# A change to a kernel

A Trainium2 kernel in raw Bass. Each change is traced through the code before it is run; then its result is given, and at the end why.

## The inputs

From the reference program:

~~~python
kernel_name = 'mk_adaln_ffn_d2_seqx_r8_70a462'
~~~

The reference program's inputs, by name, type and shape:

~~~text
x: float32 [128, 32, 256]
itok_B_1_198: int32 [128]
itok_Bx257_0_4111: int32 [128, 257]
itok_B_37_3939: int32 [128]
L0_cond_weights: float32 [200, 32, 32]
L0_ffn_gate_weight: float32 [8, 256]
L0_ffn_gate_lora_A: float32 [16, 256]
L0_ffn_gate_lora_B: float32 [8, 16]
L0_ffn_gate_up_proj: float32 [8, 256, 256]
L0_ffn_down_proj: float32 [8, 128, 256]
L0_ffn_gup_lora_A: float32 [8, 16, 256]
L0_ffn_gup_lora_B: float32 [8, 256, 16]
L0_ffn_down_lora_A: float32 [8, 16, 128]
L0_ffn_down_lora_B: float32 [8, 256, 16]
L1_cond_Wq: float32 [256, 256]
L1_cond_Wk: float32 [128, 256]
L1_cond_Wv: float32 [128, 256]
L1_cond_Wo: float32 [256, 256]
L1_cond_q_norm_scale: float32 [32]
L1_cond_k_norm_scale: float32 [32]
L1_cond_k_blocks: float32 [4112, 4, 16, 32]
L1_cond_v_blocks: float32 [4112, 4, 16, 32]
L1_ffn_w_router: float32 [2, 256]
L1_ffn_w_fc: float32 [2, 1024, 256]
L1_ffn_w_proj: float32 [2, 256, 1024]
~~~

## The kernel

This version passes the check below. Parts that the changes do not touch are left out, as marked.

~~~python
from contextlib import ExitStack
import numpy as np
import concourse.bass as bass
from concourse import mybir
from concourse.alu_op_type import AluOpType as ALU
F32 = mybir.dt.float32
I32 = mybir.dt.int32
ACT = mybir.ActivationFunctionType
AX = mybir.AxisListType
P = 128
B, T, D = 128, 32, 256
NT = B * T // P
BT = P // T
E0, I0, R0 = 8, 128, 16
E1, H1 = 2, 1024
N0 = (2 * B * T + E0 * (P - 1)) // P + 1
N1 = (B * T + E1 * (P - 1)) // P
H, G, HD = 8, 4, 32
KW = G * HD
BLK, NBLK, NPHYS = 16, 257, 4112
WIN = 128
NR = 11
NE = 3
QR = 4
KR = (WIN + T + QR - 1) // QR + 1
NK = QR * KR
OFF = WIN + QR - 2
KP = 64 + KR
RING = 8
KV_LAG = 10
NG = B // 8
NH = H + G
RW = D + 2
QK = NH * HD
SCALE = 256.0 ** -0.5
EPS = 1e-6
BIG = 65536.0
TWO_PI = 2 * np.pi
# ... lines 39 to 41 left out
def constants():
    at, cols, n = {}, [], 0
    p = np.arange(P)
    def put(name, a):
        nonlocal n
        a = np.broadcast_to(np.asarray(a, np.float32), (P, np.shape(a)[-1]))
        at[name] = (n, n + a.shape[1])
        cols.append(a)
        n += a.shape[1]
# ... lines 51 to 63 left out
    put("quad", np.tile(np.arange(QR), NR)[None, :])
# ... lines 65 to 71 left out
class Chain:
    def __init__(self, eng, sem):
        self.eng, self.sem, self.base, self.n = eng, sem, 0, 0
    def mark(self, ins):
        self.n += 1
        ins.then_inc(self.sem, 1)
    def join(self):
        self.eng.wait_ge(self.sem, self.base + self.n)
    def link(self, ins):
        self.mark(ins)
        self.join()
    def enter(self, k, per_round):
        self.start = self.base + self.n
        self.base, self.n, self.per_round = self.start + k * per_round, 0, per_round
    def leave(self, rounds):
        assert self.n == self.per_round, (self.n, self.per_round)
        self.base, self.n = self.start + rounds * self.per_round, 0
class Step:
    def __init__(self, s, r, q, n, unroll, full):
        self.s, self.r, self.q, self.n, self.unroll, self.full = s, r, q, n, unroll, full
    def has(self, off):
        return self.full or 0 <= self.s + off < self.n
    def slot(self, off=0):
        return (self.q + off) % self.unroll
    def turn(self, off=0):
        return self.r + (self.q + off) // self.unroll
def skewed(eng, n, unroll, lead, lag, chain=None, per_round=0):
    rounds = (n - lead - lag) // unroll
    for s in range(-lead, lag):
        yield Step(s, s // unroll, s % unroll, n, unroll, False)
    with eng.Fori(0, rounds) as k:
        if chain:
            chain.enter(k, per_round)
        for u in range(lag, lag + unroll):
            yield Step(k * unroll + u, k + u // unroll, u % unroll, n, unroll, True)
        if chain:
            chain.leave(rounds)
    for s in range(lag + rounds * unroll, n + lag):
        yield Step(s, s // unroll, s % unroll, n, unroll, False)
def unrolled(n, unroll, lead, lag):
    for s in range(-lead, n + lag):
        yield Step(s, s // unroll, s % unroll, n, unroll, False)
def wait(eng, sem, value):
    if isinstance(value, int):
        if value <= 0:
            return
    else:
        assert value.min_val >= 1, value.min_val
    eng.wait_ge(sem, value)
def col(ap, i, n=1):
    return ap[:, bass.ds(i, n)]
def build(nc, at, x, kv_lens, table, cond, consts, cond_w, gate_t, gate_a, gate_bt, gup, down, gup_a, gup_bt,
          down_a, down_bt, wqkv, wo, norm_scale, cache, router1, fc, proj, out):
    with ExitStack() as ctx:
        def sb(name, shape, dt=F32):
            return ctx.enter_context(nc.sbuf_tensor(name, shape, dt))
        def dram(name, shape, dt=F32):
            return nc.dram_tensor(name, shape, dt, kind="Internal").ap()
        def sem(name):
            return ctx.enter_context(nc.semaphore(name))
        def sems(name, n):
            return [sem(f"{name}{i}") for i in range(n)]
        bank = [ctx.enter_context(nc.psum_tensor(f"bank{i}", [P, 512], F32)) for i in range(8)]
# ... lines 135 to 139 left out
        slots1 = dram("slots1_in", [N1 * P, RW])
# ... lines 141 to 144 left out
        experts = sb("experts", [P, 8192])
        kvring = sb("kvring", [P, 8192])
        work = sb("work", [P, 10240])
# ... lines 148 to 173 left out
        te0 = sb("te0", [P, 80], I32)
        te1 = sb("te1", [P, 80], I32)
        def c(name):
            a, b = at[name]
            return cst[:, a:b]
        ident = c("ident")
        s_const, s_int, s_lora, s_exp0, s_w, s_exp1 = (sem(n) for n in (
            "const_in", "ints_in", "lora_in", "experts0_in", "weights_in", "experts1_in"))
        s_cond = sem("conditions_in")
        s_cwg, s_cww, s_zero, s_zw, s_zw1 = (sem(n) for n in (
            "condw_gathered", "condw_written", "zeroed", "zeros0_written", "zeros1_written"))
        s_dv, s_ac = sem("dve_chain"), sem("act_chain")
        s_diag, s_er, s_cmp, s_cnt, s_turn, s_turned, s_idx = (sem(n) for n in (
            "diag_ready", "entry_rows_ready", "entry_compare_ready", "later_writers_counted", "turn_ready",
            "turned", "indices_ready"))
        s_blk, s_gate, s_gatec, s_ang, s_rope = (sem(n) for n in (
            "entry_blocks_ready", "gate_delta_ready", "gate_folded", "angles_ready", "rope_ready"))
        s_stg, s_stw = sem("block_staged"), sem("blocks_copied")
        s_fold, s_folded = sem("lora_product_ready"), sem("lora_folded")
        block = ctx.enter_context(nc.Block())
        xt = [work[:, k * 256:k * 256 + 256] for k in range(4)]
        bd = kvring[:, 0:NT * P]
        yt = [work[:, 1536 + k * 256:1792 + k * 256] for k in range(4)]
        scratch = work[:, 2560:10240]
        s1_in = sems("x_and_condw_in", 4)
        s1_bd, s1_bd0, s1_yt, s1_y, s1_ytc, s1_yc, s1_lg, s1_lgc = (sem(n) for n in (
            "blockdiag_in", "blockdiag_zeroed", "y_turned_ready", "y_ready", "y_turned_copied", "y_copied", "logits_ready", "logits_copied"))
        s_oh, s_rank, s_slot, s_m, s_me = (sem(n) for n in (
            "onehot_ready", "ranks_ready", "slots_ready", "margin_ready", "margin_exp_ready"))
        s_sc0, s_sc1 = sem("rows_scattered0"), sem("rows_scattered1")
        xs = [work[:, k * 256:k * 256 + 256] for k in range(4)]
        xst = [work[:, 1024 + k * 256:1280 + k * 256] for k in range(2)]
# ... lines 206 to 208 left out
        os_ = [work[:, 2304 + k * 256:2560 + k * 256] for k in range(4)]
        s2_in, s2_out = sems("slot_tile_in", 4), sems("slot_tile_stored", 4)
        s2_t, s2_tc, s2_g, s2_sg, s2_a, s2_ta, s2_tac, s2_d, s2_dc = (sem("l0_" + n) for n in (
            "turned", "turned_copied", "gate_up", "silu", "hidden", "hidden_turned", "hidden_turned_copied",
            "down", "down_copied"))
        gbank = [bank[2], bank[3], bank[6], bank[7]]
# ... lines 215 to 222 left out
        ms, sd, rinv = ([work[:, 9216 + k * 32 + j * 16:9228 + k * 32 + j * 16] for j in range(2)] for k in range(3))
        s3_og, s3_x, s3_st, s3_sc = sems("experts_out_in", 4), sems("x_in", 4), sems("x1_stored", 4), sems("kv_scattered", 4)
        s3_c, s3_t, s3_tc, s3_q, s3_sq, s3_v, s3_ms, s3_sd, s3_xn, s3_qk, s3_tq, s3_tqc = (sem("qkv_" + n) for n in (
            "combined", "turned", "turned_copied", "projected", "squared", "v_copied", "mean_square", "root",
            "normed", "roped", "q_turned", "q_turned_copied"))
        pbank = [bank[2], bank[3], bank[6], bank[7]]
# ... lines 229 to 237 left out
        qb = [cosine[:, k * 256:k * 256 + 256] for k in range(2)]
        junk = [sine[:, k * 256:k * 256 + 256] for k in range(2)]
        wdiff = wr1[:, 0:D]
        kbank, sbank, tbank, vbank = bank[0], [bank[1:3], bank[3:5]], bank[5], bank[6:8]
        s4_in = sems("kv_rows_in", RING)
        s4_qb = sems("att_q_in", 2)
        s4_pen = sems("att_penalty_in", 4)
        s4_rr = sem("att_ranks_read")
        (s4_kt, s4_ktc, s4_s, s4_ttr, s4_ex, s4_ri, s4_pn, s4_tp, s4_tpc, s4_pv,
         s4_oc, s4_w, s4_wc) = (sem("att_" + n) for n in (
             "k_turned", "k_turned_copied", "scores", "masked",
             "exp", "recip", "probs", "probs_turned", "probs_turned_copied", "pv", "o_copied", "projected",
             "projected_copied"))
        ys = [work[:, k * RW:k * RW + RW] for k in range(4)]
        yst = [work[:, 1032 + k * 256:1288 + k * 256] for k in range(2)]
        half = [work[:, 1544 + k * 512:2056 + k * 512] for k in range(2)]
        lk = [work[:, 2568 + k * 512:3080 + k * 512] for k in range(2)]
        av = [work[:, 3592 + k * 512:4104 + k * 512] for k in range(2)]
        avt = [work[:, 4616 + k * 512:5128 + k * 512] for k in range(2)]
        x1g = [work[:, 5640 + k * 256:5896 + k * 256] for k in range(2)]
        res = [work[:, 6152 + k * 256:6408 + k * 256] for k in range(2)]
        meta = [work[:, 6664 + k * 2:6666 + k * 2] for k in range(4)]
        ew = [work[:, 6672 + k:6673 + k] for k in range(2)]
        wt = [work[:, 6674 + k:6675 + k] for k in range(2)]
        s6_in, s6_x, s6_st = sems("slot1_tile_in", 4), sems("x1_gathered", 2), sems("result_scattered", 2)
        s6_t, s6_tc, s6_f, s6_h, s6_l, s6_a, s6_ta, s6_tac, s6_p, s6_r, s6_m, s6_e, s6_w = (sem("l1_" + n) for n in (
            "turned", "turned_copied", "fc", "halved", "leaky", "squared", "hidden_turned", "hidden_turned_copied",
            "proj", "result", "token_copied", "margin_exp", "weight"))
        gup_v = experts[:, 0:E0 * 512]
        down_v = experts[:, E0 * 512:E0 * 768]
        fc_v = experts[:, 0:E1 * 2048]
        proj_v = experts[:, E1 * 2048:E1 * 4096]
        lora_gup_a, lora_gup_b = qt[0:R0, 0:2048], qt[0:R0, 2048:4096]
        lora_down_a, lora_down_b = qt[0:R0, 4096:5120], qt[0:R0, 5120:7168]
        copies_blocks = copies.rearrange("(b k r) f -> k b (r f)", k=NE, r=BLK)
        cache_blocks = cache.rearrange("(n r) f -> n (r f)", r=BLK)
        cache_quads = cache.rearrange("(n r) f -> n (r f)", r=QR)
        copies_quads = copies.rearrange("(n r) f -> n (r f)", r=QR)
        block_buffer = kvring[:, 4096:8192]
        cw_buffer = rows[:, 0:T * T]
        diag = scratch[:, 5376:5888]
        later = scratch[:, 6272:6272 + NE * NE * B]
        covers = index_work[:, 256:304]
        dest_b = index_work[:, 320:448]
        quad_row = index_work[:, 448:448 + QR * NR]
        in_pair = [scratch[:, 256 + w * P:256 + w * P + P] for w in range(2)]
        onehot0, onehot1 = route[:, 1024:1280], route[:, 1024:1024 + 2 * E1]
        def stage3_drained(eng):
            eng.wait_ge(s3_tq, NT)
            for k in range(4):
                eng.wait_ge(s3_st[k], 16 * NT // 4)
                eng.wait_ge(s3_sc[k], 16 * NT // 4)
        @block.sync
        def _(sp):
            sp.dma_start(cond_i[:], cond).then_inc(s_cond, 16)
            sp.dma_start(kv_i[:], kv_lens).then_inc(s_int, 16)
            sp.dma_start(cst[:], consts).then_inc(s_const, 16)
            sp.dma_start(table_i[:], table).then_inc(s_int, 16)
            sp.dma_start(gate_sb[:], gate_t).then_inc(s_w, 16)
            sp.dma_start(gate_a_sb[:], gate_a).then_inc(s_w, 16)
            sp.dma_start(gate_bt_sb[:], gate_bt).then_inc(s_w, 16)
            sp.wait_ge(s_cwg, 16)
            sp.dma_start(cw_dram.rearrange("(b c) d -> b (c d)", b=B), cw_buffer).then_inc(s_cww, 16)
            sp.wait_ge(s_cww, 16)
            sp.wait_ge(s1_bd0, 1)
            for j in range(BT):
                sp.dma_start(bd[T * j:T * j + T, :].rearrange("c (i d) -> c i d", i=NT)[:, :, T * j:T * j + T],
                             cw_dram.rearrange("(i j c) d -> j c i d", j=BT, c=T)[j]).then_inc(s1_bd, 16)
            for st in skewed(sp, NT, 4, 0, 4):
                if not st.has(0):
                    continue
                wait(sp, s1_y, st.s - 3)
                sp.dma_start(xt[st.q], x[bass.ds(st.s * P, P), :]).then_inc(s1_in[st.q], 16)
            sp.wait_ge(s_sc0, 16 * 2 * NT)
            for st in skewed(sp, N0, 4, 3, 9):
                if st.has(3):
                    wait(sp, s2_t, st.s)
                    sp.dma_start(xs[st.slot(3)], slots0[bass.ds((st.s + 3) * P, P), :]).then_inc(s2_in[st.slot(3)], 16)
                if st.has(-8):
                    sp.wait_ge(s2_dc, st.s - 7)
                    sp.dma_start(slots0_out[bass.ds((st.s - 8) * P, P), :], os_[st.slot(-8)]).then_inc(
                        s2_out[st.slot(-8)], 16)
            sp.wait_ge(s2_d, N0)
            sp.dma_start(fc_v, fc).then_inc(s_exp1, 16)
            sp.dma_start(proj_v, proj).then_inc(s_exp1, 16)
            for k in range(4):
                sp.wait_ge(s2_out[k], 16 * ((N0 + 3 - k) // 4))
            for st in skewed(sp, NT, 4, 3, 5):
                if st.has(3):
                    wait(sp, s3_c, st.s)
                    sp.dma_start(xr[st.slot(3)], x[bass.ds((st.s + 3) * P, P), :]).then_inc(s3_x[st.slot(3)], 16)
                if st.has(-1):
                    sp.wait_ge(s3_c, st.s)
                    sp.dma_start(x1_dram[bass.ds((st.s - 1) * P, P), :], x1s[st.slot(-1)]).then_inc(
                        s3_st[st.slot(-1)], 16)
            stage3_drained(sp)
            sp.wait_ge(s3_tqc, NT)
            for b in range(B):
                if b % BT == 0:
                    tile = b // BT
                    wait(sp, s4_s, BT * (tile - 1))
                    sp.dma_start(qb[tile % 2], qt[:, tile * 256:tile * 256 + 256]).then_inc(s4_qb[tile % 2], 16)
                offset = nc.s_assert_within(sp.value_load(offset_i[0:1, b:b + 1]), 0, OFF,
                                            skip_runtime_bounds_check_because="offsets lie in the table")
                wait(sp, s4_ttr, 2 * (b - 3))
                sp.dma_start(pen[b % 4], c("window")[:, bass.ds(offset, NK)]).then_inc(s4_pen[b % 4], 16)
            sp.wait_ge(s_sc1, 16 * NT)
            for i in range(N1):
                wait(sp, s6_t, i - 3)
                wait(sp, s6_m, i - 3)
                sp.dma_start(ys[i % 4], slots1[i * P:i * P + P, :]).then_inc(s6_in[i % 4], 16)
            for k in range(2):
                sp.wait_ge(s6_st[k], 16 * ((N1 + 1 - k) // 2))
        @block.gpsimd
        def _(pool):
            def gather(dst, src, index, done, bound=None):
                kw = {} if bound is None else {"bounds_check": bound, "oob_is_err": False}
                pool.indirect_dma_start(dst, None, src, bass.IndirectOffsetOnAxis(ap=index, axis=0), **kw).then_inc(done, 16)
            def scatter(dst, src, index, done, bound=None):
                kw = {} if bound is None else {"bounds_check": bound, "oob_is_err": False}
                pool.indirect_dma_start(dst, bass.IndirectOffsetOnAxis(ap=index, axis=0), src, None, **kw).then_inc(done, 16)
            pool.wait_ge(s_cond, 16)
            gather(cw_buffer, cond_w.rearrange("s c d -> s (c d)"), cond_i[:, 0:1], s_cwg)
            pool.wait_ge(s_slot, 1)
            pool.wait_ge(s1_yc, NT)
            pool.wait_ge(s_zw, 16 * (NT // 4))
            for i in range(NT):
                for j in range(2):
                    scatter(slots0, rows[:, i * RW:i * RW + D], slot_i[:, j * NT + i:j * NT + i + 1], s_sc0)
# ... lines 367 to 375 left out
            def cached(i):
                wait(pool, s4_pv, 2 * (i - RING + 1))
                gather(kv[i % RING], cache_quads, read_i[:, i:i + 1], s4_in[i % RING], NPHYS * BLK // QR - 1)
            def written(i):
                pool.wait_ge(s4_in[i % RING], 32 * (i // RING) + 16)
                gather(kv[i % RING], copies_quads, read_i[:, B // 2 + i:B // 2 + i + 1], s4_in[i % RING], NE * B * BLK // QR - 1)
# ... lines 382 to 399 left out
            def scatter_tile(i):
                pool.wait_ge(s_slot, i // 2 + 2)
                pool.wait_ge(s4_wc, i + 1)
                scatter(slots1, rows[:, i * RW:i * RW + RW], slot_i[:, 2 * NT + i:2 * NT + i + 1], s_sc1)
            stage3_drained(pool)
            pool.wait_ge(s3_tqc, NT)
# ... lines 406 to 417 left out
            token = lambda i: meta[i % 4][:, 0:1].bitcast(I32)
            for i in range(-2, N1):
                m = i + 2
                if m < N1:
                    pool.wait_ge(s6_in[m % 4], 16 * (m // 4) + 16)
                    wait(pool, s6_e, m - 3)
                    wait(pool, s6_st[m % 2], 16 * (m // 2 - 1))
                    pool.tensor_copy(meta[m % 4].bitcast(I32), ys[m % 4][:, D:RW].bitcast(I32)).then_inc(s6_m, 1)
                if 0 <= i + 1 < N1:
                    pool.wait_ge(s6_m, i + 2)
                    wait(pool, s6_r, i)
                    gather(x1g[(i + 1) % 2], x1_dram, token(i + 1), s6_x[(i + 1) % 2], B * T - 1)
                if i >= 0:
                    pool.wait_ge(s6_r, i + 1)
                    scatter(out, res[i % 2], token(i), s6_st[i % 2], B * T - 1)
        @block.scalar
        def _(act):
# ... lines 435 to 450 left out
            NZ = N0 * 4 // NT
            for st in skewed(act, NT, 4, 0, 0):
                if st.q == 0:
                    act.dma_start(slot_tiles(slots0)[:, bass.ds(st.turn() * NZ, NZ), :],
                                  zeros[:, None, :].broadcast_to([P, NZ, D])).then_inc(s_zw, 16)
                act.wait_ge(s1_y, st.s + 1)
                act.activation(col(rows, st.s * RW, D), bank[st.q % 2][:, 0:D], ACT.Copy).then_inc(s1_yc, 1)
            act.wait_ge(s_m, 1)
            act.activation(weight[:, NT:2 * NT], weight[:, NT:2 * NT], ACT.Exp).then_inc(s_me, 1)
            act.dma_start(slot_tiles(slots1), fill1[:, None, :].broadcast_to([P, N1, RW])).then_inc(s_zw1, 16)
            act.wait_ge(s_ang, 1)
            act.activation(sine[:], sine[:], ACT.Sin).then_inc(s_rope, 1)
            act.activation(cosine[:], cosine[:], ACT.Sin).then_inc(s_rope, 1)
            for st in skewed(act, N0, 4, 3, 5):
                if st.has(0):
                    q = st.q % 2
# ... lines 467 to 469 left out
                if st.has(-3):
# ... lines 471 to 473 left out
                    act.activation(hat[q], bank[4 + q][:, 0:P], ACT.Copy).then_inc(s2_tac, 1)
            for st in skewed(act, NT, 4, 2, 6):
                if st.has(1):
                    q = st.slot(1) % 2
# ... lines 478 to 498 left out
            stage3_drained(act)
            for st in skewed(act, B, 8, 5, 12):
                if st.has(-3):
                    q = st.slot(-3) % 2
# ... lines 503 to 517 left out
                    for g in range(2):
                        act.activation(pr[q][:, g * NK:g * NK + NK], sc[q][:, g * NK:g * NK + NK], ACT.Exp,
                                       bias=mn[q][:, g:g + 1], scale=-1.0, accum_out=sm[q][:, g:g + 1]).then_inc(s4_ex, 1)
            for st in skewed(act, 2 * N1, 8, 3, 2):
                if st.q % 2 == 1 and st.has(3):
                    tile, tile_slot, t = 4 * st.turn(3) + st.slot(3) // 2, st.slot(3) // 2, st.slot(3) // 2 % 2
                    act.wait_ge(s6_t, tile + 1)
                    wait(act, s6_f, 2 * tile - 2)
                    act.activation(yst[t], bank[7 * t][:, 0:D], ACT.Copy).then_inc(s6_tc, 1)
                    act.wait_ge(s6_m, tile + 1)
                    wait(act, s6_w, tile - 1)
                    act.activation(ew[t], meta[tile_slot][:, 1:2], ACT.Exp).then_inc(s6_e, 1)
                if st.has(2):
                    h = st.s + 2
                    act.wait_ge(s6_f, h + 1)
                    wait(act, s6_l, h - 1)
                    act.activation(half[st.slot(2) % 2], bank[1 + st.slot(2) % 2][:, :], ACT.Copy, scale=0.5).then_inc(s6_h, 1)
                    act.wait_ge(s6_l, h + 1)
                    wait(act, s6_ta, h - 1)
                    act.activation(av[st.slot(2) % 2], lk[st.slot(2) % 2], ACT.Square).then_inc(s6_a, 1)
        @block.tensor
        def _(pe):
            pe.wait_ge(s_const, 16)
            pe.wait_ge(s_w, 16 * 7)
            for h in range(2):
                mm = pe.matmul(bank[3][:, h * E0:h * E0 + E0], gate_a_sb[:, h * P:h * P + P], gate_bt_sb[:, :],
                               start=True, stop=True)
            mm.then_inc(s_gate, 1)
            pe.wait_ge(s1_bd, 16 * BT)
            pe.wait_ge(s_gatec, 1)
            for st in unrolled(NT, 4, 2, 3):
                if st.has(2):
                    q, tile = st.slot(2), st.s + 2
                    pe.wait_ge(s1_in[q], 16 * st.turn(2) + 16)
                    wait(pe, s1_yc, tile - 1)
                    pe.matmul(bank[q % 2][:, 0:D], bd[:, tile * P:tile * P + P], xt[q], start=True, stop=True).then_inc(s1_y, 1)
                if st.has(0):
                    pe.wait_ge(s1_yc, st.s + 1)
                    wait(pe, s1_ytc, st.s - 1)
                    for h in range(2):
                        mm = pe.transpose(bank[2 + st.q % 2][:, h * P:h * P + P],
                                          rows[:, st.s * RW + h * P:st.s * RW + h * P + P], ident)
                    mm.then_inc(s1_yt, 1)
                if st.has(-2):
# ... lines 562 to 568 left out
            def ranks(onehot, n, turn):
                pe.wait_ge(s_oh, turn)
                pe.matmul(bank[6][:, 0:n], c("before"), onehot, start=True, stop=True)
                pe.matmul(bank[7][:, 0:n], c("ones"), onehot, start=True, stop=True).then_inc(s_rank, 1)
# ... lines 573 to 591 left out
            pe.wait_ge(s_turn, 1)
            pe.transpose(bank[2][:, 0:P], dest_b, ident)
            for w in range(2):
                pe.matmul(bank[2][:, P + w * B // 2:P + (w + 1) * B // 2], in_pair[w], c("couple"), start=True, stop=True)
            pe.matmul(bank[2][:, 3 * P:4 * P], c("ones"), diag[:, 0:P], start=True, stop=True).then_inc(s_turned, 1)
            pe.wait_ge(s_idx, 1)
            def expert_of(te, tile, n):
                v = pe.value_load(te[0:1, bass.ds(tile, 1)])
                return nc.s_assert_within(v, 0, n - 1, skip_runtime_bounds_check_because="tile experts are clamped")
            tile_experts = {}
            for st in unrolled(N0, 4, 3, 6):
                if st.has(-4):
                    q = st.slot(-4) % 2
                    weights = down_v[:, bass.ds(tile_experts.pop(st.s - 4) * 256, 256)]
                    pe.wait_ge(s2_tac, st.s - 3)
                    pe.wait_ge(s2_tc, min(st.s + 2, N0))
                    wait(pe, s2_dc, st.s - 5)
                    pe.matmul(bank[st.q % 2][:, D:2 * D], hat[q], weights, start=True, stop=True).then_inc(s2_d, 1)
                if st.has(1):
                    q = st.slot(1)
                    expert = tile_experts[st.s + 1] = expert_of(te0, st.s + 1, E0)
                    weights = [gup_v[:, h * 256:][:, bass.ds(expert * 512, 256)] for h in range(2)]
                    pe.wait_ge(s2_tc, st.s + 2)
                    wait(pe, s2_a, st.s - 2)
                    for h in range(2):
                        mm = pe.matmul(gbank[q][:, 0:256], xst[q % 2][:, h * P:h * P + P], weights[h],
                                       start=(h == 0), stop=(h == 1))
                    mm.then_inc(s2_g, 1)
# ... lines 620 to 626 left out
                if st.has(-2):
                    q = st.q % 2
                    pe.wait_ge(s2_a, st.s - 1)
                    wait(pe, s2_tac, st.s - 3)
                    pe.transpose(bank[4 + q][:, 0:P], ha[q], ident).then_inc(s2_ta, 1)
            for st in skewed(pe, NT, 4, 2, 6):
                if st.has(0):
# ... lines 634 to 640 left out
                if st.has(-4):
# ... lines 642 to 644 left out
                    for h in range(2):
                        mm = pe.transpose(bank[4 + q % 2][:, h * P:h * P + P], qkv[q][:, h * P:h * P + P], ident)
                    mm.then_inc(s3_tq, 1)
                if st.has(2):
# ... lines 649 to 651 left out
                    for h in range(2):
                        mm = pe.transpose(bank[q % 2][:, h * P:h * P + P], x1s[q][:, h * P:h * P + P], ident)
                    mm.then_inc(s3_t, 1)
            stage3_drained(pe)
            pe.wait_ge(s3_tqc, NT)
            def group_ranks(g):
                pe.wait_ge(s_oh, g + 2)
                pe.matmul(kbank[:, 448:448 + 2 * E1], c("before"), onehot1, start=True, stop=False)
                pe.matmul(kbank[:, 448 + E1:448 + 2 * E1], c("ones"), onehot1[:, 0:E1], start=False, stop=True)
                for i in range(2):
                    mm = pe.matmul(kbank[:, 464:464 + E1], c("ones"), onehot1[:, i * E1:i * E1 + E1],
                                   start=(i == 0), stop=(i == 1))
                mm.then_inc(s_rank, 1)
            for st in skewed(pe, B, 16, 4, 19):
                if st.q % 2 == 0 and st.has(4):
                    q, pair = st.slot(4), 8 * st.turn(4) + st.slot(4) // 2
# ... lines 668 to 673 left out
                    for r in range(QR):
                        mm = pe.transpose(kbank[:, r * KP:r * KP + KP], kv[q // 2][0:KP, r * 256:r * 256 + KW], ident[0:KP, 0:KP])
                    mm.then_inc(s4_kt, 1)
                elif st.q % 8 == 2 and st.has(-18):
# ... lines 678 to 700 left out
                if st.has(-2):
# ... lines 702 to 707 left out
                        wait(pe, s4_wc, 4 * st.turn(-3) + st.slot(-3) // 4 - 1)
                    for r in range(QR):
                        mm = pe.transpose(tbank[0:KP, r * P:r * P + P],
                                          pn[couple][:, (q % 2) * 512 + r * P:(q % 2) * 512 + r * P + KP], ident)
                    mm.then_inc(s4_tp, 1)
                if st.has(-3):
                    q, t, tile = st.slot(-3), st.slot(-3) // 4 % 2, 4 * st.turn(-3) + st.slot(-3) // 4
                    if not st.has(-2):
                        pe.wait_ge(s4_tpc, st.s - 2)
                        pe.wait_ge(s4_pv, st.s - 3)
                    for r in range(QR):
                        for g in range(2):
                            for j in range(2):
                                p0, k0 = HD * (2 * ((q + j) % 2) + g), 64 * j
                                mm = pe.matmul(vbank[t][p0:p0 + HD, 0:D].rearrange("p (h b t) -> p b h t", h=2, b=BT)[:, q % 4 - q % 2 + j, :, :],
                                               kv[q // 2][k0:k0 + KR, r * 256 + KW + p0:r * 256 + KW + p0 + HD],
                                               pt[q % 2][k0:k0 + KR, r * P + 64 * g:r * P + 64 * g + 64], start=(r == 0), stop=(r == QR - 1))
                    mm.then_inc(s4_pv, 1)
            pe.wait_ge(s_exp1, 32)
            pe.wait_ge(s_slot, NG + 2)
            for st in skewed(pe, 2 * N1, 8, 4, 4):
                if st.has(2):
                    n, t, tile = st.slot(2) % 2, st.slot(2) // 2 % 2, 4 * st.turn(2) + st.slot(2) // 2
                    if n == 0:
                        fc_expert = expert_of(te1, tile, E1) * 2048
                    weights = [fc_v[:, h * H1 + n * 512:][:, bass.ds(fc_expert, 512)] for h in range(2)]
                    pe.wait_ge(s6_tc, tile + 1)
                    wait(pe, s6_l, st.s + 1)
                    for h in range(2):
                        mm = pe.matmul(bank[1 + n][:, :], yst[t][:, h * P:h * P + P],
                                       weights[h], start=(h == 0), stop=(h == 1))
                    mm.then_inc(s6_f, 1)
                if st.has(0):
                    n, t, tile = st.q % 2, st.q // 2 % 2, 4 * st.turn() + st.q // 2
                    if n == 0:
                        proj_expert = expert_of(te1, tile, E1) * 2048
                    weights = [proj_v[:, (4 * n + k) * D:][:, bass.ds(proj_expert, D)] for k in range(4)]
                    pe.wait_ge(s6_tac, st.s + 1)
                    if n == 0:
                        wait(pe, s6_r, tile - 1)
                    for k in range(4):
                        mm = pe.matmul(bank[5 + t][:, 0:D], avt[n][:, k * P:k * P + P],
                                       weights[k],
                                       start=(n == 0 and k == 0), stop=(n == 1 and k == 3))
                    mm.then_inc(s6_p, 1)
                if st.has(1):
                    n = st.slot(1) % 2
                    pe.wait_ge(s6_a, st.s + 2)
                    wait(pe, s6_tac, st.s)
                    for k in range(4):
                        mm = pe.transpose(bank[3 + n][:, k * P:k * P + P], av[n][:, k * P:k * P + P], ident)
                    mm.then_inc(s6_ta, 1)
                if st.q % 2 == 0 and st.has(4):
                    t, tile = st.slot(4) // 2, 4 * st.turn(4) + st.slot(4) // 2
                    pe.wait_ge(s6_in[t], 16 * st.turn(4) + 16)
                    wait(pe, s6_tc, tile - 1)
                    for h in range(2):
                        mm = pe.transpose(bank[7 * (t % 2)][:, h * P:h * P + P], ys[t][:, h * P:h * P + P], ident)
                    mm.then_inc(s6_t, 1)
        @block.vector
        def _(dve):
            ch = Chain(dve, s_dv)
            link = ch.link
            dve.memset(bd, 0.0).then_inc(s1_bd0, 1)
            dve.memset(fill1[:, 0:D], 0.0)
            dve.memset(fill1[:, D:D + 1].bitcast(I32), int(BIG))
            dve.memset(fill1[:, D + 1:RW], 0.0)
            dve.memset(scratch[:, 7424:7680], 0.0).then_inc(s_zero, 1)
            dve.wait_ge(s_const, 16)
            dve.wait_ge(s_int, 32)
            length, first, last_off = small[:, 0:1], small[:, 2:3], small[:, 4:5]
            slots, blocks, owner = small[:, 8:22], small[:, 24:38], small[:, 40:54]
            link(dve.tensor_copy(length, kv_i[:]))
            link(dve.tensor_scalar(small[:, 1:2], length, 1.0 - WIN, 0.0, ALU.add, ALU.max))
            link(dve.tensor_copy(small_i[:, 0:1], small[:, 1:2]))
            dve.tensor_scalar(small_i[:, 1:2], kv_i[:], 4, None, ALU.arith_shift_right)
# ... lines 784 to 798 left out
            for k in range(NE):
                dve.tensor_scalar(diag[:, k * B:k * B + B], ident, blocks[:, k:k + 1], None, ALU.mult)
            dve.tensor_scalar(diag[:, NE * B:], ident, length, None, ALU.mult).then_inc(s_diag, 1)
            dve.wait_ge(s_gate, 1)
            dve.scalar_tensor_tensor(out=gate_sb[:], in0=bank[3][:, 0:2 * E0], scalar=2.0, in1=gate_sb[:],
                                     op0=ALU.mult, op1=ALU.add).then_inc(s_gatec, 1)
            for st in skewed(dve, NT, 4, 0, 4):
                if st.has(0):
                    dve.wait_ge(s1_yt, st.s + 1)
# ... lines 808 to 812 left out
            def by_expert(ap, n):
                return ap.rearrange("p (i e) -> p i e", e=n)
            def spread(ap, n):
                return ap[:, :, None].broadcast_to([P, NT, n])
# ... lines 817 to 820 left out
            def best(logits, onehot, top):
                link(dve.tensor_reduce(top, by_expert(logits, E0), AX.X, ALU.max))
                link(dve.tensor_tensor(by_expert(b_eq, E0), by_expert(logits, E0), spread(top, E0), ALU.is_equal))
                link(dve.tensor_tensor(by_expert(b_eq, E0), by_expert(b_eq, E0), rev, ALU.mult))
                link(dve.tensor_reduce(b_small[:, 96:128], by_expert(b_eq, E0), AX.X, ALU.max))
                link(dve.tensor_tensor(by_expert(onehot, E0), rev, spread(b_small[:, 96:128], E0), ALU.is_equal))
# ... lines 827 to 854 left out
            def pick(onehot, n, dst):
                link(dve.tensor_tensor(b_prod[:, 0:NT * n], onehot, b_slot[:, 0:NT * n], ALU.mult))
                link(dve.tensor_reduce(b_small[:, 64:96], by_expert(b_prod[:, 0:NT * n], n), AX.X, ALU.add))
                return dve.tensor_copy(dst, b_small[:, 64:96])
            slots_of(E0, 1, te0)
            link(pick(b_first, E0, slot_i[:, 0:NT]))
            pick(b_second, E0, slot_i[:, NT:2 * NT]).then_inc(s_slot, 1)
            dve.wait_ge(s_me, 1)
            link(dve.tensor_scalar(weight[:, 0:NT], weight[:, NT:2 * NT], 1.0, None, ALU.add))
# ... lines 864 to 935 left out
            link(dve.tensor_scalar(small[:, 7:8], small[:, 7:8], float(OFF), None, ALU.add))
            dve.tensor_scalar(diag[:, 0:P], ident, small[:, 7:8], None, ALU.mult).then_inc(s_turn, 1)
            dve.wait_ge(s_turned, 1)
            tokrow = index_work[:, 80:112]
# ... lines 940 to 949 left out
            ang, turns = route[:, 0:512], route[:, 512:1024]
            dve.wait_ge(s_slot, 1)
            link(dve.tensor_tensor(ang.rearrange("p (i f) -> p i f", f=16), tokpos[:, :, None].broadcast_to([P, NT, 16]),
                                   c("freq")[:, None, :].broadcast_to([P, NT, 16]), ALU.mult))
# ... lines 954 to 1037 left out
            link(dve.memset(counts, 0.0))
            for st in skewed(dve, B, 8, 4, 19, ch, 6):
                if st.has(1):
                    q = st.slot(1) % 2
# ... lines 1042 to 1051 left out
                if st.q == 2 and st.has(-18):
                    g = st.turn(-18)
                    dve.wait_ge(s_rank, g + 2)
                    ranks1 = by_expert(kbank[:, 448:448 + 2 * E1], E1)
                    link(dve.tensor_tensor(by_expert(placed, E1), ranks1, counts[:, None, :].broadcast_to([P, 2, E1]), ALU.add))
                    dve.tensor_tensor(counts, counts, kbank[:, 464:464 + E1], ALU.add).then_inc(s4_rr, 1)
                    link(dve.tensor_tensor(placed, placed, onehot1, ALU.mult))
                    at0, at1 = by_expert(placed, E1)[:, :, 0], by_expert(placed, E1)[:, :, 1]
                    link(dve.scalar_tensor_tensor(out=where, in0=by_expert(onehot1, E1)[:, :, 1], scalar=float(N1 * P - 1),
                                                  in1=at0, op0=ALU.mult, op1=ALU.add))
                    link(dve.tensor_tensor(where, where, at1, ALU.subtract))
                    dve.tensor_copy(col(slot_i, 2 * NT + g * 2, 2), where).then_inc(s_slot, 1)
                if st.has(1):
                    q = st.slot(1) % 2
# ... lines 1066 to 1079 left out
                if st.q == 0 and st.has(-16):
                    g = st.turn(-16)
                    oh1 = by_expert(onehot1, E1)
                    margin = col(margins, g * 2, 2)
                    ch.join()
# ... lines 1085 to 1088 left out
                if st.has(3):
                    q = st.slot(3) % 2
                    wait(dve, s4_ex, 2 * (st.s + 2))
                    dve.wait_ge(s4_s, st.s + 4)
                    dve.wait_ge(s4_pen[st.slot(3) % 4], 16 * (2 * st.turn(3) + st.slot(3) // 4) + 16)
                    dve.memset(guard[:, q:q + 1], 0.0)
                    for g in range(2):
                        dve.tensor_tensor_reduce(sc[q][:, g * NK:g * NK + NK], sbank[q][g][:, 0:NK], pen[st.slot(3) % 4],
                                                 1.0, 3e38, ALU.add, ALU.min, mn[q][:, g:g + 1]).then_inc(s4_ttr, 1)
            dve.wait_ge(s_slot, NG + 1)
            link(dve.tensor_scalar(b_small[:, 56:57], counts[:, 0:1], 1.0 / P, None, ALU.mult))
            dve.tensor_scalar(te1[:], c("tileno"), b_small[:, 56:57], None, ALU.is_ge).then_inc(s_slot, 1)
            for st in skewed(dve, 2 * N1, 4, 3, 4, ch, 2):
                if st.has(2):
                    q = st.slot(2) % 2
                    dve.wait_ge(s6_h, st.s + 3)
                    wait(dve, s6_a, st.s + 1)
                    dve.tensor_tensor(lk[q], bank[1 + q][:, :], half[q], ALU.max).then_inc(s6_l, 1)
                if st.has(1):
                    q = st.slot(1) % 2
                    dve.wait_ge(s6_ta, st.s + 2)
                    wait(dve, s6_p, st.s)
                    dve.tensor_copy(avt[q], bank[3 + q][:, :]).then_inc(s6_tac, 1)
                if st.q % 2 == 0 and st.has(0):
                    t, tile = st.q // 2, 2 * st.r + st.q // 2
                    dve.wait_ge(s6_e, tile + 1)
                    link(dve.tensor_scalar(wt[t], ew[t], 1.0, None, ALU.add))
                    dve.reciprocal(wt[t], wt[t]).then_inc(s6_w, 1)
                if st.q % 2 == 1 and st.has(0):
                    t, tile = st.q // 2, 2 * st.r + st.q // 2
                    dve.wait_ge(s6_p, st.s + 1)
                    dve.wait_ge(s6_x[t], 16 * st.r + 16)
                    wait(dve, s6_st[t], 16 * st.r)
                    dve.wait_ge(s6_w, tile + 1)
                    dve.scalar_tensor_tensor(out=res[t], in0=bank[5 + t][:, 0:D], scalar=wt[t], in1=x1g[t],
                                             op0=ALU.mult, op1=ALU.add).then_inc(s6_r, 1)
def kernel(**inputs):
    import concourse.bacc as bacc
    from concourse.bass_utils import run_bass_kernel_spmd as run
    a = {k: np.asarray(v) for k, v in inputs.items()}
    def halves(w):
        return w.reshape(-1, P, w.shape[-1]).transpose(1, 0, 2).reshape(P, -1)
# ... lines 1131 to 1136 left out
    arrays = {
# ... lines 1138 to 1155 left out
        "cache": cache,
        "router1": np.broadcast_to(a["L1_ffn_w_router"].reshape(1, -1), (P, E1 * D)),
        "fc": a["L1_ffn_w_fc"].transpose(0, 2, 1).reshape(E1, 2, P, H1).transpose(2, 0, 1, 3).reshape(P, -1),
        "proj": a["L1_ffn_w_proj"].transpose(0, 2, 1).reshape(E1, H1 // P, P, D).transpose(2, 0, 1, 3).reshape(P, -1),
    }
    arrays = {k: np.ascontiguousarray(v) for k, v in arrays.items()}
    nc = bacc.Bacc("TRN2", target_bir_lowering=False, num_devices=1)
    args = [nc.dram_tensor(f"in_{k}", v.shape, mybir.dt.from_np(v.dtype), kind="ExternalInput").ap()
            for k, v in arrays.items()]
    out = nc.dram_tensor("out_x", (B * T, D), F32, kind="ExternalOutput").ap()
# ... lines 1166 to 1168 left out
def norm_rows(q_scale, k_scale):
    row = np.concatenate([np.tile(q_scale, H), np.tile(k_scale, G)])
    return np.broadcast_to(row[None, :], (P, QK))
~~~

## The check

Each version is built for the chip and then run in the instruction-level simulator with its race detector on. The run must end, and the outputs must be finite and agree with the reference within bounds. A version can fail by a data race, a semaphore race, a deadlock, NaN or inf, wrong values, a read of memory that it has not written, or a refusal by the build. The simulator fills memory that was never written with NaN and refuses most reads of bytes that still belong to an earlier tile.

## Change 1, to the kernel above

~~~diff
--- before.py
+++ after.py
@@ -253,19 +253,19 @@
         half = [work[:, 1544 + k * 512:2056 + k * 512] for k in range(2)]
         lk = [work[:, 2568 + k * 512:3080 + k * 512] for k in range(2)]
         av = [work[:, 3592 + k * 512:4104 + k * 512] for k in range(2)]
-        avt = [work[:, 4616 + k * 512:5128 + k * 512] for k in range(2)]
         x1g = [work[:, 5640 + k * 256:5896 + k * 256] for k in range(2)]
         res = [work[:, 6152 + k * 256:6408 + k * 256] for k in range(2)]
         meta = [work[:, 6664 + k * 2:6666 + k * 2] for k in range(4)]
         ew = [work[:, 6672 + k:6673 + k] for k in range(2)]
         wt = [work[:, 6674 + k:6675 + k] for k in range(2)]
+        s6_fc = sems("l1_fc_in", 2)
         s6_in, s6_x, s6_st = sems("slot1_tile_in", 4), sems("x1_gathered", 2), sems("result_scattered", 2)
-        s6_t, s6_tc, s6_f, s6_h, s6_l, s6_a, s6_ta, s6_tac, s6_p, s6_r, s6_m, s6_e, s6_w = (sem("l1_" + n) for n in (
-            "turned", "turned_copied", "fc", "halved", "leaky", "squared", "hidden_turned", "hidden_turned_copied",
+        s6_t, s6_tc, s6_f, s6_h, s6_l, s6_a, s6_p, s6_r, s6_m, s6_e, s6_w = (sem("l1_" + n) for n in (
+            "turned", "turned_copied", "fc", "halved", "leaky", "squared",
             "proj", "result", "token_copied", "margin_exp", "weight"))
         gup_v = experts[:, 0:E0 * 512]
         down_v = experts[:, E0 * 512:E0 * 768]
-        fc_v = experts[:, 0:E1 * 2048]
+        fc_s = [experts[:, k * 2048:k * 2048 + 2048] for k in range(2)]
         proj_v = experts[:, E1 * 2048:E1 * 4096]
         lora_gup_a, lora_gup_b = qt[0:R0, 0:2048], qt[0:R0, 2048:4096]
         lora_down_a, lora_down_b = qt[0:R0, 4096:5120], qt[0:R0, 5120:7168]
@@ -318,7 +318,6 @@
                     sp.dma_start(slots0_out[bass.ds((st.s - 8) * P, P), :], os_[st.slot(-8)]).then_inc(
                         s2_out[st.slot(-8)], 16)
             sp.wait_ge(s2_d, N0)
-            sp.dma_start(fc_v, fc).then_inc(s_exp1, 16)
             sp.dma_start(proj_v, proj).then_inc(s_exp1, 16)
             for k in range(4):
                 sp.wait_ge(s2_out[k], 16 * ((N0 + 3 - k) // 4))
@@ -330,6 +329,14 @@
                     sp.wait_ge(s3_c, st.s)
                     sp.dma_start(x1_dram[bass.ds((st.s - 1) * P, P), :], x1s[st.slot(-1)]).then_inc(
                         s3_st[st.slot(-1)], 16)
+            def fc_weights(tile):
+                expert = nc.s_assert_within(sp.value_load(te1[0:1, tile:tile + 1]), 0, E1 - 1,
+                                            skip_runtime_bounds_check_because="tile experts are clamped")
+                wait(sp, s6_f, 2 * tile - 2)
+                sp.dma_start(fc_s[tile % 2], fc[:, bass.ds(expert * 2048, 2048)]).then_inc(s6_fc[tile % 2], 16)
+            sp.wait_ge(s_slot, NG + 2)
+            for tile in range(2):
+                fc_weights(tile)
             stage3_drained(sp)
             sp.wait_ge(s3_tqc, NT)
             for b in range(B):
@@ -342,10 +349,13 @@
                 wait(sp, s4_ttr, 2 * (b - 3))
                 sp.dma_start(pen[b % 4], c("window")[:, bass.ds(offset, NK)]).then_inc(s4_pen[b % 4], 16)
             sp.wait_ge(s_sc1, 16 * NT)
-            for i in range(N1):
-                wait(sp, s6_t, i - 3)
-                wait(sp, s6_m, i - 3)
-                sp.dma_start(ys[i % 4], slots1[i * P:i * P + P, :]).then_inc(s6_in[i % 4], 16)
+            for i in range(N1 + 1):
+                if i < N1:
+                    wait(sp, s6_t, i - 3)
+                    wait(sp, s6_m, i - 3)
+                    sp.dma_start(ys[i % 4], slots1[i * P:i * P + P, :]).then_inc(s6_in[i % 4], 16)
+                if 2 <= i - 1 < N1:
+                    fc_weights(i - 1)
             for k in range(2):
                 sp.wait_ge(s6_st[k], 16 * ((N1 + 1 - k) // 2))
         @block.gpsimd
@@ -533,7 +543,7 @@
                     wait(act, s6_l, h - 1)
                     act.activation(half[st.slot(2) % 2], bank[1 + st.slot(2) % 2][:, :], ACT.Copy, scale=0.5).then_inc(s6_h, 1)
                     act.wait_ge(s6_l, h + 1)
-                    wait(act, s6_ta, h - 1)
+                    wait(act, s6_p, h - 1)
                     act.activation(av[st.slot(2) % 2], lk[st.slot(2) % 2], ACT.Square).then_inc(s6_a, 1)
         @block.tensor
         def _(pe):
@@ -723,46 +733,38 @@
                                                kv[q // 2][k0:k0 + KR, r * 256 + KW + p0:r * 256 + KW + p0 + HD],
                                                pt[q % 2][k0:k0 + KR, r * P + 64 * g:r * P + 64 * g + 64], start=(r == 0), stop=(r == QR - 1))
                     mm.then_inc(s4_pv, 1)
-            pe.wait_ge(s_exp1, 32)
+            pe.wait_ge(s_exp1, 16)
             pe.wait_ge(s_slot, NG + 2)
-            for st in skewed(pe, 2 * N1, 8, 4, 4):
+            for st in unrolled(2 * N1, 8, 4, 4):
                 if st.has(2):
-                    n, t, tile = st.slot(2) % 2, st.slot(2) // 2 % 2, 4 * st.turn(2) + st.slot(2) // 2
+                    n, tile = st.slot(2) % 2, (st.s + 2) // 2
+                    pe.wait_ge(s6_tc, tile + 1)
                     if n == 0:
-                        fc_expert = expert_of(te1, tile, E1) * 2048
-                    weights = [fc_v[:, h * H1 + n * 512:][:, bass.ds(fc_expert, 512)] for h in range(2)]
-                    pe.wait_ge(s6_tc, tile + 1)
+                        pe.wait_ge(s6_fc[tile % 2], 16 * (tile // 2) + 16)
                     wait(pe, s6_l, st.s + 1)
-                    for h in range(2):
-                        mm = pe.matmul(bank[1 + n][:, :], yst[t][:, h * P:h * P + P],
-                                       weights[h], start=(h == 0), stop=(h == 1))
+                    for k in range(4):
+                        for h in range(2):
+                            mm = pe.matmul(bank[1 + n][:, k * P:k * P + P], fc_s[tile % 2][:, h * H1 + n * 512 + k * P:h * H1 + n * 512 + k * P + P],
+                                           yst[tile % 2][:, h * P:h * P + P], start=(h == 0), stop=(h == 1))
                     mm.then_inc(s6_f, 1)
                 if st.has(0):
-                    n, t, tile = st.q % 2, st.q // 2 % 2, 4 * st.turn() + st.q // 2
+                    n, tile = st.q % 2, st.s // 2
                     if n == 0:
-                        proj_expert = expert_of(te1, tile, E1) * 2048
-                    weights = [proj_v[:, (4 * n + k) * D:][:, bass.ds(proj_expert, D)] for k in range(4)]
-                    pe.wait_ge(s6_tac, st.s + 1)
+                        expert = expert_of(te1, tile, E1) * 2048
+                    pe.wait_ge(s6_a, st.s + 1)
                     if n == 0:
                         wait(pe, s6_r, tile - 1)
                     for k in range(4):
-                        mm = pe.matmul(bank[5 + t][:, 0:D], avt[n][:, k * P:k * P + P],
-                                       weights[k],
+                        mm = pe.matmul(bank[5 + tile % 2][:, 0:D], av[n][:, k * P:k * P + P],
+                                       proj_v[:, (4 * n + k) * D:][:, bass.ds(expert, D)],
                                        start=(n == 0 and k == 0), stop=(n == 1 and k == 3))
                     mm.then_inc(s6_p, 1)
-                if st.has(1):
-                    n = st.slot(1) % 2
-                    pe.wait_ge(s6_a, st.s + 2)
-                    wait(pe, s6_tac, st.s)
-                    for k in range(4):
-                        mm = pe.transpose(bank[3 + n][:, k * P:k * P + P], av[n][:, k * P:k * P + P], ident)
-                    mm.then_inc(s6_ta, 1)
                 if st.q % 2 == 0 and st.has(4):
-                    t, tile = st.slot(4) // 2, 4 * st.turn(4) + st.slot(4) // 2
-                    pe.wait_ge(s6_in[t], 16 * st.turn(4) + 16)
+                    tile = (st.s + 4) // 2
+                    pe.wait_ge(s6_in[tile % 4], 16 * (tile // 4) + 16)
                     wait(pe, s6_tc, tile - 1)
                     for h in range(2):
-                        mm = pe.transpose(bank[7 * (t % 2)][:, h * P:h * P + P], ys[t][:, h * P:h * P + P], ident)
+                        mm = pe.transpose(bank[7 * (tile % 2)][:, h * P:h * P + P], ys[tile % 4][:, h * P:h * P + P], ident)
                     mm.then_inc(s6_t, 1)
         @block.vector
         def _(dve):
@@ -1104,11 +1106,6 @@
                     dve.wait_ge(s6_h, st.s + 3)
                     wait(dve, s6_a, st.s + 1)
                     dve.tensor_tensor(lk[q], bank[1 + q][:, :], half[q], ALU.max).then_inc(s6_l, 1)
-                if st.has(1):
-                    q = st.slot(1) % 2
-                    dve.wait_ge(s6_ta, st.s + 2)
-                    wait(dve, s6_p, st.s)
-                    dve.tensor_copy(avt[q], bank[3 + q][:, :]).then_inc(s6_tac, 1)
                 if st.q % 2 == 0 and st.has(0):
                     t, tile = st.q // 2, 2 * st.r + st.q // 2
                     dve.wait_ge(s6_e, tile + 1)
~~~

### Trace

1. The diff, hunk by hunk.
- Hunk 1: drops `avt`, `s6_ta`, `s6_tac`; adds `s6_fc` (2 semaphores); `fc_v` becomes two slots `fc_s[k] = experts[:, k*2048 : k*2048+2048]`.
- Hunk 2: removes the whole-`fc` load and its 16 on `s_exp1`.
- Hunk 3: adds `fc_weights(tile)` on the sync queue, plus `sp.wait_ge(s_slot, NG + 2)` and two calls, placed before `stage3_drained(sp)`.
- Hunk 4: the last sync loop runs to `N1 + 1` and calls `fc_weights(i - 1)`.
- Hunk 5: the Square into `av` waits on `s6_p` in place of `s6_ta`.
- Hunk 6: PE waits `s_exp1 >= 16`; the loop becomes `unrolled`; fc matmuls swap operands into `bank[1 + n]`; proj reads `av`; the transposes into `bank[3 + n]` go.
- Hunk 7: the DVE copy into `avt` goes, with its waits on `s6_ta` and `s6_p`.

2. Constants. `NT` = 128·32/128 = 32, `BT` = 4, `NG` = 16, `N1` = (4096 + 2·127)//128 = 33. So `NG + 2` = 18.

3. Who raises `s_slot` to 18? Every printed increment is on DVE:
- `pick(b_second, ...).then_inc(s_slot, 1)`: value 1.
- In the attention loop, under `st.q == 2 and st.has(-18)`: `dve.tensor_copy(col(slot_i, 2 * NT + g * 2, 2), where).then_inc(s_slot, 1)`. It fires at s = 18, 26, ..., 138, that is g = 0..15, values 2..17.
- After the loop, `dve.wait_ge(s_slot, NG + 1)` (17, agreeing with the count), then the write of `te1` with `.then_inc(s_slot, 1)`: value 18.
The total matches PE's `pe.wait_ge(s_slot, NG + 2)` before it reads `te1`. Parts of the DVE block are left out, but the total of 18 leaves no room for a further increment ahead of `te1`. Value 18 therefore comes only after DVE has issued its whole attention loop.

4. What does that loop need from the sync queue? The DVE loop is `skewed(dve, B, 8, 4, 19, ...)`, s from -4. At s = -3, `st.has(3)` holds (0 <= 0 < 128), `slot(3)` = (5 + 3) % 8 = 0, `turn(3)` = -1 + 1 = 0. The line is `dve.wait_ge(s4_pen[0], 16 * (0 + 0) + 16)`, a wait for 16. The only increment of `s4_pen` is `sp.dma_start(pen[b % 4], ...).then_inc(s4_pen[b % 4], 16)` in the sync loop `for b in range(B)`. The same step also waits `s4_s >= 1`, from PE's scores; those lines are left out, and the argument does not use them.

5. Where does the new wait stand? The sync stream after hunk 3 reads: the stage-3 loop, `sp.wait_ge(s_slot, NG + 2)`, two `fc_weights`, `stage3_drained(sp)`, `sp.wait_ge(s3_tqc, NT)`, then `for b in range(B)`. The Trainium skill, "DMA: Bandwidth & Descriptors", states that a semaphore wait happens on the issuing sequencer before dispatch, so no later DMA of this queue is issued while the wait stands.
- Sync reaches the wait with `s_slot` = 1 and needs 18.
- DVE at s = -3 needs `s4_pen[0]` >= 16, has 0.
- The DMA for b = 0 lies behind the sync wait.
- The next `s_slot` increment (s = 18) lies behind DVE's wait.
No other engine increments either semaphore. The cycle sync → `s_slot` → DVE → `s4_pen[0]` → sync closes on every schedule.

6. Does anything fail before that point? At build: one semaphore fewer and two more in net terms (-2, +2), no SBUF growth. `fc_s` slices are static, as stationary [128, 128] fp32 in SBUF; moving `yst[..][:, h*P:h*P+P]` is [128, 128]; output `bank[1 + n][:, k*P:k*P+P]` is 128 fp32 columns inside one bank. The proj matmul keeps its register offset on the moving operand, output 256 columns. `fc[:, bass.ds(expert * 2048, 2048)]` has the same dtype on both sides, a plain copy, legal from the sync queue; expert 1 ends at column 4096, the width E1·2·H1. In `unrolled`, `st.s` is an int, so `wait` never reaches its `min_val` assertion. At run time, stages 1 to 3 differ only by the removed `fc` load. The remaining `proj_v` load into `experts[:, 4096:8192]` stays behind `sp.wait_ge(s2_d, N0)`. No changed access executes ahead of the stall.

7. `s_exp1`. One printed increment remains, `proj` with 16, and PE waits for 16. The old wait of 32 equalled the two printed loads, so the new count is exact.

8. The `fc_s` ring, had it been reached. `te1` is written before value 18, so the `value_load` is covered by the new wait. Tile 2 waits `s6_f >= 2`: both halves of tile 0 are done reading `fc_s[0]`. Tile 32 waits 62, tile 30 done. PE waits `s6_fc[tile % 2] >= 16*(tile//2) + 16`: tile 0 16, tile 2 32, tile 32 272, and slot 0 gets 17 loads, 272. One DMA per slot is in flight at a time. In hunk 4, i = 3 loads tile 2 and i = 33 loads tile 32, so all 33 tiles are covered. Is there a second cycle? At i = 4 sync waits `s6_t >= 1`, then `s6_f >= 4` for tile 3; PE gives `s6_f` = 4 at s = 1, needing only `ys` tiles up to 2. `ys[0]` for tile 4 is issued before that wait. This ring holds.

9. PSUM groups in `bank[1 + n]`. The order is k outer, h inner, `start=(h == 0)`. The Trainium skill, "PSUM — Partial Sum Buffer", warns that a first matmul clears the written-bits of the whole bank and breaks another open group. Here group k finishes (h = 1) before group k+1 starts, matmuls complete in program order, and only bits are cleared, so finished columns keep their data. The overwrite of the bank for half h waits `s6_l >= h - 1` (`st.s + 1`), the DVE read of half h-2, which itself followed `s6_h`.

10. Layout. `lhsT` = fc [d, hidden chunk], `rhs` = `yst` [d, token], so the output is [hidden, token] per chunk k. `half`, `lk`, `av` are elementwise. Proj takes `av[n][:, k*P:...]` as [hidden, token] against `proj_v` chunk `4n + k`, hidden rows n·512 + k·128, matching the fc columns.

11. `av` after the removed waits. Writer for half h: `wait(act, s6_p, h - 1)`, proj of half h-2 has read the same slot; h = 2 needs 1, given at PE s = 0. Reader: `pe.wait_ge(s6_a, st.s + 1)`. At PE step s, fc of half s+2 waits `s6_l >= s+1`, which needs `s6_a >= s-1` and so proj of half s-4, already issued. `yst` reuse stays under `wait(act, s6_f, 2 * tile - 2)`.

12. Weighing. The stage-6 rewrite closes at each place traced, and none of it runs. The one fault is the cycle of step 5, certain on every schedule and met at s = -3 of the attention loop, before any new read. The forecast is a deadlock: sync held at `s_slot >= 18`, DVE held at `s4_pen[0] >= 16`.

Verdict before the run: it deadlocks (chance of passing: 2 in 100).

### Result

The version deadlocked.

~~~text
DeadlockException: Deadlock detected!
simulate(): machine quiescent with 29 timeline(s) still parked — deadlock:
  Core 0: DVE waits for PE, PE waits for SP, SP waits for DVE.
  The program has branches, so an instruction said to be still to come may never run.
  Core 0: DVE is stuck at I-13851 (EventSemaphore, just before kernel.py:1096): att_scores (Sem211) is 0 and must be >= 1. PE I-
~~~

## Trying a fix

Steps 4 and 5 found it: DVE's printed wait, `att_scores` (Sem211) 0 of 1, is the step 4 `s4_s` wait; PE waits for SP, held at `s_slot >= 18`. The message is cut after "PE I-". The wait and both preloads must follow the whole `pen` loop.

~~~diff
--- before.py
+++ after.py
@@ -335,7 +335,4 @@
                 wait(sp, s6_f, 2 * tile - 2)
                 sp.dma_start(fc_s[tile % 2], fc[:, bass.ds(expert * 2048, 2048)]).then_inc(s6_fc[tile % 2], 16)
-            sp.wait_ge(s_slot, NG + 2)
-            for tile in range(2):
-                fc_weights(tile)
             stage3_drained(sp)
             sp.wait_ge(s3_tqc, NT)
@@ -349,4 +346,7 @@
                 wait(sp, s4_ttr, 2 * (b - 3))
                 sp.dma_start(pen[b % 4], c("window")[:, bass.ds(offset, NK)]).then_inc(s4_pen[b % 4], 16)
+            sp.wait_ge(s_slot, NG + 2)
+            for tile in range(2):
+                fc_weights(tile)
             sp.wait_ge(s_sc1, 16 * NT)
             for i in range(N1 + 1):
~~~

All 128 `pen` loads are now issued before sync waits for 18, so attention can finish and DVE can write `te1`. Tiles 0 and 1 still load before PE needs `s6_fc`, whose counts stay 16 per load. The risk is the rewritten stage 6, which has never run: operand layout, the bank groups, the `av` reuse and the register-held `fc` offset. Its counts close when recounted, so a pass is likely. Chance of passing: 88 in 100.

The patched version passed the check.

The pass confirms that the cycle is gone and that the whole program, rewritten stage 6 included, meets the check; no run tested a hunk of that stage alone, and the patched version was not run on a chip. The patch cures the fault. It gives up preloading tiles 0 and 1 before attention, which the late `te1` rules out anyway. The `ys` loads stand behind value 18, as they already did in change 1. The try's "still load before PE needs `s6_fc`" holds only for the issue of the two loads; PE's wait on `s6_fc` is what covers their landing.

## Why change 1 failed

The rule: a wait must not stand ahead of anything on the same engine that its own producer needs, directly or through another engine. The counts come from the code; the Trainium skill, "DMA: Bandwidth & Descriptors", puts the wait on the issuing sequencer, before dispatch. Before the change sync loaded all of `fc` behind `s2_d` and waited for no `te1`. The cycle follows from the code on every schedule, so a chip would hang too (not run).

The trace in hindsight. Steps 3 and 5 hold and decided it.

Step 12, "DVE held at `s4_pen[0] >= 16`", is false: DVE stops one line earlier, at `s4_s >= 1`, so the reported cycle runs through PE. The `s4_pen` cycle of step 5 is real but lies behind that wait. Step 6, "one semaphore fewer", is false: two are removed and two added.

Step 3's exclusion of further increments rested partly on left-out lines, and step 4 set PE's left-out lines aside. The printed part of the message names neither sync's wait nor the one that holds PE: value 18 comes from the code, and that PE waits for the `qb` load of the same sync loop is only likely. No second fault was named. The patched version keeps the stage-6 rewrite and passes, which supports steps 7 to 11 in the simulator only.

To carry over. When a change adds a wait to an engine that issues DMAs for several stages, find the instruction that produces the awaited value and check that neither it nor anything it waits for needs a DMA or another instruction that stands later on that engine. Read the blocked consumer's waits in order, since the first unmet one is where it stops.
